# A change to a kernel

A Trainium2 kernel in raw Bass. Each change is traced through the code before it is run; then its result is given, and at the end why.

## The inputs

The reference program's inputs, by name, type and shape:

~~~text
x: float32 [6250, 256]
src: int32 [200000]
dst: int32 [200000]
edge_attr_3: float32 [200000, 3]
L0_gnn_W: float32 [256, 256]
L0_gnn_a_src: float32 [8, 32]
L0_gnn_a_dst: float32 [8, 32]
L0_gnn_edge_W: float32 [256, 3]
L0_gnn_edge_b: float32 [256]
L0_gnn_bias: float32 [256]
L0_ffn_Wr: float32 [256, 8]
L0_ffn_br: float32 [8]
L0_ffn_W1: float32 [8, 256, 512]
L0_ffn_b1: float32 [8, 512]
L0_ffn_W2: float32 [8, 512, 256]
L0_ffn_b2: float32 [8, 256]
L0_ffn_gamma: float32 [256]
L0_ffn_beta: float32 [256]
~~~

## The kernel

This version passes the check below. Parts that the changes do not touch are left out, as marked.

~~~python
from contextlib import ExitStack
import concourse.bass as bass
from concourse import mybir
F32, BF16, I32, U32 = mybir.dt.float32, mybir.dt.bfloat16, mybir.dt.int32, mybir.dt.uint32
ALU, ACT, AX = mybir.AluOpType, mybir.ActivationFunctionType, mybir.AxisListType
P = 128
N, E = 6250, 200000
D, H, HD = 256, 8, 32
EF = 3
FF, NX, TOPK = 512, 8, 2
LN_EPS = 1e-5
CAPACITY = float(-(-N * 5 // (4 * NX)))
BIG = 1e30
ALL_ONES = -1
TILES = -(-N // P)
NT = TILES + TILES % 2
LASTROWS = N - (TILES - 1) * P
NODE_RING = 4
X_PIECES = 4
W = 4
SLOTS = P * W
Q = 16 // W
PAIRS = W // 2
EPP = -(-E // P)
PADS = P * EPP - E
ROWS_MAX = N + E // W + -(-PADS // W)
BLOCKS = -(-ROWS_MAX // P) // Q * Q + (Q if (-(-ROWS_MAX // P)) % Q else 0)
STEPS = BLOCKS // Q
GROUPS = -(-BLOCKS // P)
UNIT = 256
# ... lines 31 to 34 left out
ROW = D + H
TABROW = D + 2 * H
DUMMY = TILES * P
SCRATCH = DUMMY
REC = 2 + EF + 1
SRC_BITS, MOD_BITS, WAY_BITS = 13, 7, 8
# ... lines 41 to 44 left out
KA = 3 * EF
KE = 3 * (KA + 1)
ITEMS = 2 * BLOCKS
ITILES = -(-ITEMS // P)
# ... lines 49 to 56 left out
def merge_moments(nc, dve, stats, halves, moments, made, rows=(0, NT), before=0):
# ... lines 58 to 62 left out
    dve.wait_ge(made, 6 * before + 3)
    nc.vector.tensor_scalar(moments[:, r, 0], halves[:, 0, r], 0.5, None, ALU.mult)
    nc.vector.scalar_tensor_tensor(halves[:, 3, r], halves[:, 1, r], 0.25, halves[:, 1, r], ALU.mult, ALU.mult).then_inc(made, 1)
    dve.wait_ge(made, 6 * before + 4)
# ... lines 67 to 69 left out
class Scope(ExitStack):
    def __init__(self, nc):
        super().__init__()
        self.nc = nc
    def sb(self, name, shape, dt=F32):
        return self.enter_context(self.nc.sbuf_tensor(name, shape, dt))
    def ps(self, name, shape, dt=F32):
# ... lines 77 to 85 stand in the diff
    block = bass.ds(b0, n) if not isinstance(b0, int) else slice(b0, b0 + n)
    nc.sync.dma_start(scr["block_attr"].rearrange("c (b s) -> b c s", s=SLOTS)[block, :, :], parts[0:n, :, :]).then_inc(stored, 16)
class Chain:
    def __init__(self, engine, sem, first=0):
        self.engine, self.sem, self.first, self.n = engine, sem, first, 0
    def link(self, ins):
        self.n += 1
        ins.then_inc(self.sem, 1)
    def wait(self):
        if self.n:
            self.engine.wait_ge(self.sem, self.first + self.n)
def by_unit(v):
    return v.rearrange("p (u s) -> p u s", u=HALVES)
def move_words(nc, x, j, held, to, moved):
    way = 1 << j
    x.wait()
    x.link(nc.vector.tensor_scalar(moved, held, 31 - WAY_AT - j, 31, ALU.logical_shift_left, ALU.arith_shift_right))
    x.wait()
    x.link(nc.vector.scalar_tensor_tensor(to, moved, ALL_ONES, held, ALU.bitwise_xor, ALU.bitwise_and))
    x.wait()
    x.link(nc.vector.copy_predicated(by_unit(to)[:, :, way:], by_unit(moved)[:, :, 0:UNIT - way], by_unit(held)[:, :, 0:UNIT - way]))
def move_attrs(nc, x, j, attrs, moved):
    way = 1 << j
    for f in range(EF):
        v = by_unit(attrs[:, f, :])
        ins = nc.vector.copy_predicated(v[:, :, way:][:, :, ::-1], by_unit(moved)[:, :, 0:UNIT - way][:, :, ::-1],
                                        v[:, :, 0:UNIT - way][:, :, ::-1])
# ... lines 113 to 122 stand in the diff
    x.link(nc.vector.tensor_scalar(near, near, base_mod, None, ALU.subtract))
    x.wait()
    x.link(nc.vector.tensor_scalar(near, near, P - 1, None, ALU.bitwise_and))
# ... lines 126 to 132 stand in the diff
    x.wait()
    x.link(nc.vector.tensor_scalar(flags[:, 1:P], new[:, 1:P], -BIG, None, ALU.mult))
def part_attrs(nc, x, i, attrs, parts):
    of = parts[:, EF * i:EF * (i + 1), :]
    x.wait()
    if i < 2:
        x.link(nc.vector.tensor_copy(of, attrs))
        x.wait()
# ... lines 141 to 143 left out
def prologue(nc, a, scr, keep):
    with Scope(nc) as m:
# ... lines 146 to 150 left out
        rec = m.sb("rec", [P, EPP, REC])
# ... lines 152 to 163 left out
        run_f = m.sb("run_f", [P, GROUPS * HALVES])
        run_i = m.sb("run_i", [P, GROUPS * HALVES], I32)
        slot_at = m.sb("slot_at", [P, HALVES, UNIT])
        row_at, base = keep["row_at"], keep["base"]
# ... lines 168 to 174 stand in the diff
        dummy = m.sb("no_node", [1, TABROW])
        ones = m.sb("ones", [P, P])
        zero = m.sb("zero", [P, ROW])
        stats = m.sb("stats", [P, NT, 6])
# ... lines 179 to 203 left out
        turned, moved = (work[:, 1, i * SLOTS:(i + 1) * SLOTS].bitcast(I32) for i in range(2))
        small = {n: work[:, 1, 2 * SLOTS + i * P:2 * SLOTS + (i + 1) * P] for i, n in enumerate(("near", "ok", "place", "new"))}
# ... lines 206 to 209 left out
        words = rec[:, :, :].rearrange("p e w -> p (e w)")
# ... lines 211 to 214 left out
        rec_i = rec[:, :, :].bitcast(I32)
# ... lines 216 to 230 left out
        block = m.enter_context(nc.Block())
# ... lines 232 to 244 left out
        def _(sp):
# ... lines 246 to 248 left out
            for p0, p1 in ((1, most + 1), (most + 1, whole)):
                before = bass.AP(ids.tensor, p0 * EPP - 1, [[EPP, p1 - p0], [1, EPP + 1]])
# ... lines 251 to 253 left out
            for p0, p1 in ((0, most), (most, whole)):
                sp.dma_start(src_i[p0:p1, :], a["src"][p0 * EPP:p1 * EPP].rearrange("(p e) -> p e", e=EPP)).then_inc(s["src_loaded"], 16)
            sp.dma_start(src_i[whole:P, 0:rest], a["src"][whole * EPP:E].rearrange("(p e) -> p e", p=1)).then_inc(s["src_loaded"], 16)
            for p0, p1 in ((0, most), (most, whole)):
                sp.dma_start(attr[p0:p1, :], flat[p0 * EPP * EF:p1 * EPP * EF].rearrange("(p e) -> p e", p=p1 - p0)).then_inc(s["attr_loaded"], 16)
            sp.dma_start(attr[whole:P, 0:rest * EF], flat[whole * EPP * EF:E * EF].rearrange("(p e) -> p e", p=1)).then_inc(s["attr_loaded"], 16)
# ... lines 260 to 264 left out
            sp.dma_start(bias[:, :], a["gnn_bias"].partition_broadcast(P)).then_inc(s["bias_loaded"], 16)
# ... lines 266 to 268 left out
            sp.dma_start(scr["records"][P * EPP:P * EPP + UNIT, :].rearrange("(p e) w -> p (e w)", p=P), rec_pad[:, :]).then_inc(s["rec_stored"], 16)
            sp.wait_ge(s["attr_copied"], 1)
            sp.wait_ge(s["rec_filled"], 3)
            sp.dma_start(scr["records"][0:P * EPP, :].rearrange("(p e) w -> p (e w)", p=P), words).then_inc(s["rec_stored"], 16)
            sp.wait_ge(s["dummy_made"], 4)
            sp.dma_start(scr["sums"][OUTSCR:SUM_ROWS, :].rearrange("(t p) n -> p t n", p=P),
                         zero[:, :].unsqueeze(1).broadcast_to([P, ITILES, ROW])).then_inc(s["dummy_stored"], 16)
            sp.dma_start(scr["rows"][DUMMY:DUMMY + 1, :], dummy[:, :]).then_inc(s["dummy_stored"], 16)
            def store(t, b, rows=slice(0, P)):
                sp.wait_ge(s["rows_made"], t + 1)
                to = block_of(scr["rows"].rearrange("(t p) n -> t p n", p=P), t)
                sp.dma_start(to[rows, :], out_rows[rows, b, :]).then_inc(s_stored[b], 16)
            node_loop(nc.sync, lambda: None, lambda t, b, turn: store(t, b), NT - 1)
            store(NT - 1, (NT - 1) % NODE_RING, slice(1, P))
# ... lines 283 to 289 stand in the diff
            sp.dma_start(scr["bases"].rearrange("(g p) -> p g", p=P), base_int[:, :], allow_slow_non_contiguous=True).then_inc(s["base_stored"], 16)
# ... lines 291 to 297 stand in the diff
            nc.gpsimd.iota(npos, pattern=[[-1, EPP]], base=0, channel_multiplier=-EPP,
                           allow_small_or_imprecise_dtypes=True).then_inc(s["consts_made"], 1)
            nc.gpsimd.memset(x_all[:, TILES - 1:NT, :], 0.0).then_inc(s["zeros_made"], 1)
            nc.gpsimd.memset(keep["ident"][:, :], 0.0).then_inc(s["ident_made"], 1)
# ... lines 302 to 370 left out
        def _(pe):
# ... lines 372 to 386 left out
                nc.tensor.transpose(p_last, col[:, EPP - 1:EPP], keep["ident"][:, :]).then_inc(s["last_up"], 1)
                pe.wait_ge(s["table"], made + 1)
                nc.tensor.transpose(p_carry, carry_row[0:1, n, 0:P], keep["ident"][0:1, 0:1]).then_inc(s["last_down"], 1)
# ... lines 390 to 398 left out
                    last = nc.tensor.transpose(p_xT[b][:, i, :], xn[:, b, i * P:(i + 1) * P], keep["ident"][:, :])
# ... lines 400 to 407 left out
            def first():
# ... lines 409 to 417 left out
        def _(act):
# ... lines 419 to 454 left out
            def first():
# ... lines 456 to 472 left out
        def _(dve):
# ... lines 474 to 494 left out
            def link(ins):
                count[0] += 1
                ins.then_inc(s["table"], 1)
                dve.wait_ge(s["table"], count[0])
# ... lines 499 to 525 left out
                nc.vector.tensor_scalar(corner[:, i, :], keep["ident"][:, :], slot[:, i * SUB:i * SUB + 1], None, ALU.mult).then_inc(s["corner_made"], 1)
# ... lines 527 to 606 left out
            nc.vector.tensor_copy(keep["item"][:, :, 0], base[:, :]).then_inc(s["based"], 1)
# ... lines 608 to 610 left out
            x.wait()
            nc.vector.memset(firsts[:, 0, 0:1], 0.0).then_inc(s["rows_out"], 1)
            for i in range(3):
                part_attrs(nc, x, i, planes[:, 1:, :], parts)
            x.wait()
            nc.vector.memset(firsts[:, 0, 1:2], 0.0).then_inc(s["attr_made"], 1)
            for g in range(1, GROUPS):
                make_words(x, g, keep["planes"].bitcast(I32)[:, g - 1, 0, :])
            x.wait()
# ... lines 620 to 622 left out
RING = 2
class Step:
    def __init__(self, s):
        self.s = s
    def of(self, i, u):
        self.par = u
        self.turn = i
        return self
    def next(self):
        return Step(self.s + 1).of(self.turn + (1 if self.par else 0), 1 - self.par)
    def prev(self):
# ... lines 634 to 656 stand in the diff
        dots = m.sb("dots", [P, RING, Q, W, H])
        raw = m.sb("raw", [P, Q, W, H])
        full = m.sb("full", [P, Q, W, H])
        score = m.sb("score", [P, Q, W, H])
        row_top = m.sb("row_top", [P, Q, H])
# ... lines 662 to 664 left out
        weighted = m.sb("weighted", [P, Q, W, ROW])
        sums = m.sb("sums", [P, RING, Q, ROW])
# ... lines 667 to 669 left out
        own_end = m.sb("own_end", [ITILES - 1, ITILES - 1])
        item, last_ok = keep["item"], keep["last_ok"]
        item_to = m.sb("item_to", [P, GROUPS])
        item_i = m.sb("item_i", [P, GROUPS, 2], I32)
# ... lines 674 to 683 stand in the diff
        p_turn = m.ps("p_turn", [P, 512])
        p_sum = [m.ps(f"p_sum{i}", [P, 512]) for i in range(2)]
        p_near = p_pick[:, 0:TABROW]
        p_rowT, p_back = p_turn[0:Q * H, 0:P], p_turn[:, 2 * P:2 * P + Q * H]
# ... lines 688 to 694 stand in the diff
        s_win = [m.sem(f"s_win_loaded{i}") for i in range(RING)]
# ... lines 696 to 702 stand in the diff
            for k in range(STEPS - 2):
                body(straight(k))
            last()
        assert STEPS % RING == 0 and Q == 4
        turn = P // Q
        rest = STEPS - RING - 2 - (GROUPS - 1) * turn
        assert rest > 2 and turn % RING == 0
        def base_of(engine, q, b):
            col = keep["base_i"][0:1, q.s * Q + b:q.s * Q + b + 1] if isinstance(q.s, int) else keep["base_i"][0:1, bass.ds(q.s * Q + b, 1)]
# ... lines 712 to 726 stand in the diff
                cols = scr["block_attr"].rearrange("c (n e) -> n c e", e=Q * SLOTS)
                v = block_of(cols, q.s)
                for j in range(3):
                    sp.dma_start(attrT[KA * j:KA * (j + 1), q.par, :, :].rearrange("c q e -> c (q e)"), v).then_inc(s_attr[q.par], 16)
            def load_flags(q):
                if q.since(RING):
                    sp.wait_ge(s["tops"], q.prev().s)
                rows = scr["block_flags"].rearrange("(n q) h r -> n (q h) r", q=Q)
# ... lines 735 to 744 stand in the diff
                    if b == 0 and q.since(RING):
                        sp.wait_ge(s["picked"], Q * q.prev().s)
                    sp.dma_start(win[:, q.par, b, :], scr["rows"][bass.ds(node, P), :]).then_inc(s_win[q.par], 16)
            def store(q):
                sp.wait_ge(s["sums"], Q * q.s + Q)
                rows = scr["sums"][0:BLOCKS * P, :].rearrange("(n q p) e -> n p q e", q=Q, p=P)
# ... lines 751 to 760 stand in the diff
                if q.since(1):
                    store(q.prev())
# ... lines 763 to 769 stand in the diff
                sp.wait_ge(s["items_made"], 3)
                for name, tile in (("items", item), ("item_of", item_i)):
                    sp.dma_start(scr[name].rearrange("(g p) e -> p g e", p=P), tile[:, :, :]).then_inc(s["items_stored"], 16)
            def items_in():
                sp.wait_ge(s["items_stored"], 32)
# ... lines 775 to 788 left out
            for k in range(RING):
                load(straight(k))
            for k in range(RING):
                body(straight(k))
# ... lines 793 to 799 stand in the diff
            for k in range(RING + (GROUPS - 1) * turn, STEPS - 2):
                body(straight(k))
                if k == ITEMS_AT:
                    items_out()
                if k == ITEMS_AT + 2:
                    items_in()
            last()
# ... lines 807 to 815 stand in the diff
                    if b or q.since(1):
                        pool.wait_ge(s["near"], Q * q.s + b)
# ... lines 818 to 824 stand in the diff
                    gather(straight(k))
                early_steps = -(-(ITILES - 1) * P // (2 * Q) // RING) * RING
                assert early_steps <= STEPS - 2 * RING
# ... lines 828 to 830 left out
                for t in range(ITILES - 1):
                    pool.indirect_dma_start(keep["parts"][:, t, :], None, scr["sums"][0:early_steps * Q * P, :],
                                            bass.IndirectOffsetOnAxis(ap=keep["item_of"][:, t:t + 1], axis=0)).then_inc(keep["pool_dma"]["parts"], 16)
            steps(gather, last)
        @block.tensor
        def _(pe):
            def front(q, b):
                n = q.s * Q + b
                some = b or q.since(1)
                if b == 0:
                    pe.wait_ge(s_attr[q.par], 48 * (q.turn + 1))
# ... lines 842 to 849 left out
                if some:
                    pe.wait_ge(s["near"], n)
                if b == 0:
                    pe.wait_ge(s["hotT"], q.s + 1)
                    pe.wait_ge(s_win[q.par], 16 * Q * (q.turn + 1))
                nc.tensor.matmul(p_near, hotT[:, q.par, b, :], win[:, q.par, b, :], start=True, stop=True).then_inc(s["picked"], 1)
            def turn_rows(q):
                pe.wait_ge(s["row_top"], q.s + 1)
                if q.since(1):
                    pe.wait_ge(s["below"], q.s)
                nc.tensor.transpose(p_rowT, row_top[:, :, :].rearrange("p q h -> p (q h)"), keep["ident"][:, :]).then_inc(s["rowT"], 1)
            def turn_back(q):
                pe.wait_ge(s["tops"], q.s + 1)
                nc.tensor.sem_inc(s["waited_by_pe"], 1)
                nc.tensor.transpose(p_back, tops[:, q.par, :], keep["ident"][0:Q * H, 0:Q * H]).then_inc(s["back"], 1)
            def add_up(q, b):
                n = q.s * Q + b
                pe.wait_ge(s["hot"], n + 1)
                pe.wait_ge(s["weighted"], n + 1)
                if b == 0:
                    pe.wait_ge(s["own_weight"], q.s + 1)
                if b > 1 or q.since(1):
                    pe.wait_ge(s["sums"], n - 1)
# ... lines 873 to 881 stand in the diff
                    add_up(before, 2)
                turn_back(q)
                if ahead:
# ... lines 885 to 892 left out
                add_up(q, 1)
            def last():
                body(straight(STEPS - 2), 1)
# ... lines 896 to 901 stand in the diff
            steps(body, last)
        @block.scalar
# ... lines 904 to 926 stand in the diff
                if q.since(RING):
                    before = q.prev()
                    act.wait_ge(s["full"], before.s)
                    act.wait_ge(s["prod"], PAIRS * (Q * (before.s - 1) + b + 1))
                nc.scalar.copy(near[:, q.par, b, :], p_near).then_inc(s["near"], 1)
            def weights(q):
                act.wait_ge(s["below"], q.s + 1)
                if q.since(1):
                    act.wait_ge(s["summed"], Q * q.s)
                of = below[:, :, :, :].rearrange("p q k h -> p (q k) h")
                nc.scalar.activation(p_weight.rearrange("p q k h -> p (q k) h"), of, ACT.Exp).then_inc(s["weight"], 1)
                nc.scalar.activation(weighted[:, :, :, D:ROW].rearrange("p q k h -> p (q k) h"), of, ACT.Exp).then_inc(s["own_weight"], 1)
            def keep_tops(q):
                act.wait_ge(s["tops"], q.s + 1)
                to = keep["tops"][:, q.s, :] if isinstance(q.s, int) else keep["tops"][:, bass.ds(q.s, 1), :].rearrange("p o e -> p (o e)")
                nc.scalar.copy(to, tops[:, q.par, 0:P:P - 1]).then_inc(s["tops_kept"], 1)
            def move_sums(q, b):
                n = q.s * Q + b
                act.wait_ge(s["summed"], n + 1)
                if q.since(RING):
                    act.wait_ge(s_stored[q.par], 16 * q.turn)
                nc.scalar.copy(sums[:, q.par, b, :], p_sum[b % 2][:, 0:ROW]).then_inc(s["sums"], 1)
            def body(q, ahead=2):
                n, before = q.next(), q.prev()
# ... lines 951 to 986 left out
        def _(dve):
# ... lines 988 to 1013 left out
                nc.vector.tensor_reduce(row_top[:, :, :], score[:, :, :, :].rearrange("p q k h -> p q h k"), AX.X, ALU.max).then_inc(s["row_top"], 1)
# ... lines 1015 to 1039 left out
            def body(q, ahead=True):
                n, before = q.next(), q.prev()
# ... lines 1042 to 1058 left out
            def prepare_merge():
                row, col = keep["item_row"], keep["item_col"]
                pairs = row[:, 0:ITEMS].rearrange("p (b e) -> p b e", e=2)
                even_i, own, gain, flags, to = keep["even_i"], keep["own"], keep["gain"], keep["chain_flags"], keep["to"]
# ... lines 1063 to 1068 left out
                nc.vector.memset(keep["at_end"][:, :, :], 0.0).then_inc(s["merge"], 1)
                nc.vector.memset(flags[:, :], -BIG).then_inc(s["merge"], 1)
                dve.wait_ge(s["merge"], 4)
                nc.vector.tensor_tensor(gain[:, 1:BLOCKS], pairs[0:1, 0:BLOCKS - 1, 0], pairs[0:1, 1:BLOCKS, 0], ALU.subtract).then_inc(s["merge"], 1)
                nc.vector.tensor_scalar(even_i[:, :], even_i[:, :], 1, None, ALU.bitwise_and).then_inc(s["merge"], 1)
                nc.vector.tensor_tensor(ends[:, :], col[:, :], keep["item_next"][:, :], ALU.not_equal).then_inc(s["merge"], 1)
                nc.vector.tensor_tensor(away[:, :], keep["item_of"][:, :], own[:, :], ALU.subtract).then_inc(s["merge"], 1)
                nc.vector.tensor_tensor(flags[:, 1:ITEMS], row[0:H, 1:ITEMS], row[0:H, 0:ITEMS - 1], ALU.not_equal).then_inc(s["merge"], 1)
                nc.vector.tensor_tensor(keep["twice"][:, :], pairs[0:H, :, 1], pairs[0:H, :, 0], ALU.is_equal).then_inc(s["merge"], 1)
                ends_of = row[:, 0:(ITILES - 1) * P].rearrange("p (t q) -> p t q", q=P)[:, :, P - 1]
                last_node = ends_of[0:ITILES - 1, :]
                nc.vector.tensor_tensor(own_end[:, :], last_node, keep["ident"][0:ITILES - 1, 0:ITILES - 1], ALU.mult).then_inc(s["merge"], 1)
                for t in range(ITILES - 1):
                    nc.vector.tensor_tensor(keep["at_end"][:, t, t:t + 1], col[:, t:t + 1], ends_of[:, t:t + 1], ALU.is_equal).then_inc(s["merge"], 1)
                n = 11 + ITILES - 1
                dve.wait_ge(s["merge"], n)
                nc.vector.tensor_scalar(gain[:, 1:BLOCKS], gain[:, 1:BLOCKS], float(P), None, ALU.add).then_inc(s["merge"], 1)
                nc.vector.tensor_copy(even[:, :], even_i[:, :]).then_inc(s["merge"], 1)
                nc.vector.tensor_scalar(flags[:, 1:ITEMS], flags[:, 1:ITEMS], -BIG, None, ALU.mult).then_inc(s["merge"], 1)
                nc.vector.tensor_reduce(last_of[:, :], own_end[:, :], AX.X, ALU.add).then_inc(s["merge"], 1)
                for t in range(ITILES):
                    rows = P if t < ITILES - 1 else ITEMS - t * P
                    nc.vector.tensor_scalar(keep["together"][0:rows, t, :], row[0:rows, t * P:(t + 1) * P], col[0:rows, t:t + 1], None, ALU.is_equal).then_inc(s["merge"], 1)
                dve.wait_ge(s["merge"], n + 4 + ITILES)
                nc.vector.tensor_scalar(ends[:, :], ends[:, :], even[:, 0:1], None, ALU.mult).then_inc(s["merge"], 1)
                nc.vector.scalar_tensor_tensor(keep["goes_on"][:, :, :], row[0:ITILES - 1, :].rearrange("o (t p) -> o t p", p=P), last_of[:, 0:1],
                                               spread(keep["later"][:, :], P), ALU.is_equal, ALU.mult).then_inc(s["merge"], 1)
                dve.wait_ge(s["merge"], n + 5 + ITILES)
                nc.vector.tensor_tensor(away[:, :], away[:, :], ends[:, :], ALU.mult).then_inc(s["merge"], 1)
# ... lines 1098 to 1103 stand in the diff
                if k == 0:
                    x.n, x.first = 0, i * EXPANDED
                if k < 2 * WAY_BITS:
                    held, to = (words, turned[:, :]) if k // 2 % 2 == 0 else (turned[:, :], words)
                    if k % 2 == 0:
                        move_words(nc, x, WAY_BITS - 1 - k // 2, held, to, moved[:, :])
                    else:
# ... lines 1111 to 1117 stand in the diff
                elif k == 2 * WAY_BITS + 1:
                    part_attrs(nc, x, 0, attrs, parts)
                elif k == 2 * WAY_BITS + 2:
                    part_attrs(nc, x, 1, attrs, parts)
                    part_attrs(nc, x, 2, attrs, parts)
# ... lines 1123 to 1128 stand in the diff
                nc.vector.tensor_copy(item_i[:, :, 0], keep["row_at"][:, :]).then_inc(s["items_made"], 1)
                y.wait()
                y.link(nc.vector.tensor_tensor(last_new[:, :], item[:, :, 1], item[:, :, 0], ALU.not_equal))
                y.link(nc.vector.tensor_tensor(item_to[:, :], item[:, :, 1], item[:, :, 0], ALU.subtract))
                y.wait()
                y.link(nc.vector.tensor_tensor(last_new[:, :], last_new[:, :], last_ok[:, :], ALU.mult))
                y.wait()
                y.link(nc.vector.tensor_tensor(item_to[:, :], item_to[:, :], last_new[:, :], ALU.mult))
                y.link(nc.vector.tensor_tensor(item[:, :, 1], item[:, :, 1], keep["block_f"][:, :], ALU.add))
                y.wait()
                y.link(nc.vector.tensor_tensor(item_to[:, :], item_to[:, :], keep["row_at"][:, :], ALU.add))
                y.link(nc.vector.tensor_tensor(item[:, :, 1], item[:, :, 1], last_ok[:, :], ALU.mult))
                y.wait()
                nc.vector.tensor_copy(item_i[:, :, 1], item_to[:, :]).then_inc(s["items_made"], 1)
                nc.vector.tensor_tensor(item[:, :, 1], item[:, :, 1], keep["block_f"][:, :], ALU.subtract).then_inc(s["items_made"], 1)
            def last():
# ... lines 1145 to 1147 left out
                for b in range(2, Q):
                    weigh(straight(STEPS - 1), b)
            nc.vector.memset(attrT[:, :, :, :], 1.0).then_inc(s["ones_set"], 1)
            nc.vector.memset(flags[:, :, :], 0.0).then_inc(s["ones_set"], 1)
# ... lines 1152 to 1157 stand in the diff
                body(straight(k))
            for i in range(GROUPS - 1):
                for u in range(turn):
                    body(straight(RING + i * turn + u))
# ... lines 1162 to 1167 left out
def merge_blocks(nc, scr, keep):
    with Scope(nc) as m:
# ... lines 1170 to 1172 left out
        scale = m.sb("item_scale", [H, ITEMS])
# ... lines 1174 to 1194 left out
        rows = lambda t: P if t < ITILES - 1 else last_n
        blocks_in = lambda g: min(P, BLOCKS - g * P)
        block = m.enter_context(nc.Block())
# ... lines 1198 to 1213 left out
        def _(dve):
# ... lines 1215 to 1220 left out
                nc.vector.tensor_scalar(in_row[0:n, g, :], keep["node_at"][0:n, :], keep["base_mod"][0:n, g:g + 1], gains[0:n, g:g + 1],
                                        ALU.is_equal, ALU.mult).then_inc(s["hots"], 1)
            dve.wait_ge(s["tops_in"], 16 * Q)
            odd = flat.rearrange("h (b e) -> h b e", e=2)[:, :, 1]
            flags = keep["chain_flags"]
# ... lines 1226 to 1273 left out
                nc.tensor.transpose(p_scales[0:n, t, :], scale[:, t * P:t * P + n], keep["ident"][0:H, 0:H]).then_inc(s["turned"], 1)
# ... lines 1275 to 1290 left out
                    nc.tensor.matmul(p_past[:, P:P + 1], keep["before"][:, :], past[:, P - 1:P], start=True, stop=True).then_inc(s["carry"], 1)
                if t == 3:
                    pe.wait_ge(s["at_made"], 1)
                    nc.tensor.transpose(p_at[:, :], sum_row[:, :], keep["ident"][0:NT, 0:NT]).then_inc(s["at_up"], 1)
EXP_AT = (3, 17, 24)
INDEX_AT = 22
def epilogue(nc, a, scr, keep, out):
# ... lines 1298 to 1304 left out
    with Scope(nc) as m:
# ... lines 1306 to 1346 left out
        block = m.enter_context(nc.Block())
# ... lines 1348 to 1370 left out
        def _(pool):
# ... lines 1372 to 1377 left out
            for g, (t0, t1) in enumerate(firsts):
                for t in range(t0, min(t1, TILES)):
                    rows = P if t < TILES - 1 else LASTROWS
# ... lines 1381 to 1394 left out
        def _(pe):
            def turn(t, b):
                rows = P if t < TILES - 1 else LASTROWS
# ... lines 1398 to 1401 left out
                    last = nc.tensor.transpose(p_T[b][:, i, :], moe[:, t, i * P:(i + 1) * P], keep["ident"][:, :])
# ... lines 1403 to 1448 left out
        def _(act):
# ... lines 1450 to 1483 left out
            def gelu(j, b, cols=2 * P):
                for n in range(TOPK * hidden):
# ... lines 1486 to 1489 left out
                    nc.scalar.activation(act_h[:, b, n, 0:cols], p_up[n % 4][:, 0:cols], ACT.Gelu,
                                         bias=b1[:, k, f:f + 1]).then_inc(s["act_h"], 1)
# ... lines 1492 to 1549 left out
            def link(ins):
                count[0] += 1
                ins.then_inc(s["small"], 1)
                dve.wait_ge(s["small"], count[0])
# ... lines 1554 to 1570 left out
            link(nc.vector.tensor_tensor(r_["scale"][:, :], r_["q"][:, :], r_["under"][:, :], ALU.add))
# ... lines 1572 to 1638 left out
        "a_dst": "L0_gnn_a_dst", "edge_W": "L0_gnn_edge_W", "edge_b": "L0_gnn_edge_b", "gnn_bias": "L0_gnn_bias",
        "Wr": "L0_ffn_Wr", "br": "L0_ffn_br", "W1": "L0_ffn_W1", "b1": "L0_ffn_b1", "W2": "L0_ffn_W2",
        "b2": "L0_ffn_b2", "gamma": "L0_ffn_gamma", "beta": "L0_ffn_beta"}
def build(nc, a, out):
# ... lines 1643 to 1650 stand in the diff
        pool_dma = {n: m.sem("s_pool_" + n) for n in ("enc_loaded", "enc_moved", "subs", *(f"runs{g}" for g in range(GROUPS)), "parts")}
        acc_loaded = [m.sem(f"s_acc_loaded{g}") for g in range(5)]
        whole = dict(spent=[], pool_dma=pool_dma, acc_loaded=acc_loaded, sum_at=m.sb("sum_at", [P, NT], I32), ident=m.sb("ident", [P, P]), x1=m.sb("x1", [P, NT, D]))
        edge_part(nc, a, scr, whole)
        epilogue(nc, a, scr, whole, out)
def edge_part(nc, a, scr, whole):
    with Scope(nc) as m:
        keep = dict(
            whole, node_at=m.sb("node_at", [P, P]), expander=m.sb("expander", [KE, D], BF16),
            base_i=m.sb("base_i", [1, BLOCKS], I32), tops=m.sb("block_tops", [Q * H, STEPS, 2]),
            base_mod=m.sb("base_mod", [P, GROUPS]), base_tile=m.sb("base_tile", [P, GROUPS]),
            item_row=m.sb("item_row", [P, ITILES * P]), item_col=m.sb("item_col", [P, ITILES]), item_next=m.sb("item_next", [P, ITILES]),
            item_of=m.sb("item_of_in", [P, ITILES], I32), items_loaded=m.sem("s_items_loaded"),
            even_i=m.sb("item_even_i", [P, 1], I32), own=m.sb("item_own", [P, ITILES]), tile_at=m.sb("tile_at", [P, NT]),
            node_id=m.sb("node_id", [P, NT]), before=m.sb("before", [NT, NT]), later=m.sb("later", [ITILES - 1, ITILES]),
# ... lines 1666 to 1671 stand in the diff
        def over_planes(rows, n):
            at_[0] += n
            assert at_[0] <= (GROUPS - 1) * PLANES * SLOTS
# ... lines 1675 to 1698 left out
~~~

## The check

Each version is built for the chip and then run in the instruction-level simulator with its race detector on. The run must end, and the outputs must be finite and agree with the reference within bounds. A version can fail by a data race, a semaphore race, a deadlock, NaN or inf, wrong values, a read of memory that it has not written, or a refusal by the build. The simulator fills memory that was never written with NaN and refuses most reads of bytes that still belong to an earlier tile. The race detector takes semaphore waits and drains, with what follows from them, as order. Queue order serves between TensorE's matmuls and transposes, except in the row-tile case below; on another engine it does not order a compute instruction's write after an earlier compute instruction's read, whatever the distance. It also counts as data races, when nothing orders them, two engines on one PSUM bank and 32-partition quadrant, reads included; two matmuls from different row tiles of one tiling mode into one bank and quadrant; and two Pool instructions in which different Q7 cores both read or both write the same 16 partitions, the cores being counted from each operand's start partition. A wait on an engine's compute instruction covers its earlier compute instructions. Most reads of SBUF or PSUM bytes last written under another tensor's name are refused, padding included.

## Change 1, to the kernel above

~~~diff
--- before.py
+++ after.py
@@ -77,9 +77,8 @@
         return self.enter_context(self.nc.psum_tensor(name, shape, dt))
     def sem(self, name):
         return self.enter_context(self.nc.semaphore(name))
-def store_table(nc, scr, b0, n, ro, flags, places, stored):
+def store_table(nc, scr, b0, n, flags, places, stored):
     block = bass.ds(b0, n) if not isinstance(b0, int) else slice(b0, b0 + n)
-    nc.sync.dma_start(scr["block_rows"][block, :], ro[0:n, :, :].rearrange("p r w -> p (r w)")).then_inc(stored, 16)
     nc.sync.dma_start(scr["block_flags"][block, :, :], flags[0:n, :].unsqueeze(1).broadcast_to([n, H, P])).then_inc(stored, 16)
     nc.sync.dma_start(scr["block_places"][block, :], places[0:n, :]).then_inc(stored, 16)
 def store_attrs(nc, scr, b0, n, parts, stored):
@@ -113,10 +112,12 @@
     x.link(ins)
 def make_rows_of(nc, x, words, base, base_mod, t, ro, flags, item, last_ok):
     x.wait()
-    nc.vector.tensor_scalar(ro[:, :, 0:W].bitcast(I32), words.rearrange("p (r k) -> p r k", k=W), (1 << SRC_BITS) - 1, DUMMY,
-                            ALU.bitwise_and, ALU.bitwise_xor)
+    x.link(nc.vector.tensor_scalar(ro[:, 0:W, :].bitcast(I32), words.rearrange("p (r k) -> p k r", k=W), (1 << SRC_BITS) - 1, DUMMY,
+                                   ALU.bitwise_and, ALU.bitwise_xor))
     heads = words.rearrange("p (r k) -> p r k", k=W)[:, :, 0]
     near, ok, place, new = t["near"][:, :], t["ok"][:, :], t["place"][:, :], t["new"][:, :]
+    x.wait()
+    nc.vector.tensor_copy(ro[:, 0:W, :], ro[:, 0:W, :].bitcast(I32))
     nc.vector.tensor_scalar(ok, heads, float(1 << VALID_AT), None, ALU.is_ge)
     x.link(nc.vector.tensor_scalar(near, heads, SRC_BITS, P - 1, ALU.logical_shift_right, ALU.bitwise_and))
     x.wait()
@@ -126,7 +127,7 @@
     x.wait()
     x.link(nc.vector.scalar_tensor_tensor(place, near, 1.0, ok, ALU.add, ALU.mult))
     x.wait()
-    nc.vector.tensor_scalar(ro[:, :, W], place, -1.0, 1.0, ALU.mult, ALU.add)
+    nc.vector.tensor_scalar(ro[:, W, :], place, -1.0, 1.0, ALU.mult, ALU.add)
     x.link(nc.vector.tensor_tensor(new[:, 1:P], place[:, 1:P], place[:, 0:P - 1], ALU.not_equal))
     nc.vector.tensor_copy(last_ok, ok[:, P - 1:P])
     x.link(nc.vector.tensor_tensor(item, base, place[:, P - 1:P], ALU.add))
@@ -168,7 +169,7 @@
         base_mod, base_tile = keep["base_mod"], keep["base_tile"]
         firsts = m.sb("firsts", [P, 2, GROUPS])
         row = m.sb("first_row", [P, GROUPS])
-        ro = m.sb("ro", [P, P, W + 1])
+        ro = keep["ro"]
         flags = m.sb("flags", [P, P])
         base_int = m.sb("base_int", [P, GROUPS], I32)
         bias = m.sb("bias", [P, D])
@@ -283,7 +284,7 @@
             for b in range(NODE_RING):
                 sp.wait_ge(s_stored[b], 16 * len(range(b, NT, NODE_RING)))
             sp.wait_ge(s["rows_out"], 1)
-            store_table(nc, scr, 0, P, ro, flags, small["place"], s["table_stored"])
+            store_table(nc, scr, 0, P, flags, small["place"], s["table_stored"])
             sp.wait_ge(s["attr_made"], 1)
             store_attrs(nc, scr, 0, P, parts, s["table_stored"])
             sp.wait_ge(s["base_made"], 1)
@@ -291,7 +292,7 @@
             sp.wait_ge(s["base_stored"], 16)
             sp.dma_start(keep["base_i"][:, :], scr["bases"][0:BLOCKS].rearrange("(o n) -> o n", o=1)).then_inc(s["base_loaded"], 16)
             sp.wait_ge(s["base_loaded"], 16)
-            sp.wait_ge(s["table_stored"], 64)
+            sp.wait_ge(s["table_stored"], 48)
             sp.wait_ge(s["dummy_stored"], 32)
         @block.gpsimd
         def _(pool):
@@ -634,23 +635,20 @@
         return Step(self.s - 1).of(self.turn - (0 if self.par else 1), 1 - self.par)
     def since(self, n):
         return not isinstance(self.s, int) or self.s >= n
-EXPANDED = 4 * WAY_BITS + 7 + 5
+EXPANDED = 4 * WAY_BITS + 8 + 5
 STORED_AT, LOADED_AT = 22, P // Q - RING - 2
-ROWS_RING = 4
+TURNED_AT = 2 * WAY_BITS + 3
 ITEMS_AT = RING + (GROUPS - 1) * (P // Q) + 1
 def straight(k):
     return Step(k).of(k // RING, k % RING)
 def edge_loop(nc, a, scr, keep):
     with Scope(nc) as m:
-        rec = m.sb("rec_in", [P, ROWS_RING, Q, W + 1])
-        rec_i = rec[:, :, :, :].bitcast(I32)
         attrT = m.sb("attrT", [KE, RING, Q, SLOTS], BF16)
         flags = m.sb("flags_in", [Q * H, RING, P + 1])
         win = m.sb("win", [P, RING, Q, TABROW])
         src = m.sb("src_in", [P, RING, Q, W, TABROW])
         apart = m.sb("apart", [P, P])
         hot = m.sb("hot", [P, RING, Q, P])
-        places = m.sb("places", [P, RING, Q, P])
         hotT = m.sb("hotT", [P, RING, Q, P])
         near = m.sb("near", [P, RING, Q, TABROW])
         prod = m.sb("prod", [P, W, D])
@@ -674,10 +672,13 @@
         last_new = m.sb("last_new", [P, GROUPS])
         turned = m.sb("l_words_turned", [P, SLOTS], I32)
         moved = m.sb("l_moved", [P, SLOTS], I32)
-        ro = m.sb("l_ro", [P, P, W + 1])
+        ro = keep["ro"]
+        row_src = m.sb("row_src", [P, 2, W, P], I32)
+        row_near = m.sb("row_near", [P, 2, P])
         head_flags = m.sb("l_flags", [P, P])
         parts = m.sb("l_parts", [P, KA, SLOTS], BF16)
-        small = {n: m.sb("l_rows_" + n, [P, P], dt) for n, dt in (("near", I32), ("ok", F32), ("place", F32), ("new", F32))}
+        small = {n: m.sb("l_rows_" + n, [P, P], dt) for n, dt in (("near", I32), ("ok", F32), ("place", F32))}
+        small["new"] = head_flags
         last_of = m.sb("last_of", [ITILES - 1, 1])
         p_enc = [m.ps(f"p_enc{i}", [P, 2, D]) for i in range(4)]
         p_pick = m.ps("p_pick", [P, 512])
@@ -688,7 +689,6 @@
         p_weight = p_turn[:, 3 * P:3 * P + Q * W * H].rearrange("p (q k h) -> p q k h", q=Q, k=W)
         assert Q * W * H <= P
         row_of = lambda v: v.rearrange("p (q h) -> p q h", q=Q)
-        s_rec = [m.sem(f"s_rec_loaded{i}") for i in range(ROWS_RING)]
         s_attr = [m.sem(f"s_attr_loaded{i}") for i in range(RING)]
         s_flags = [m.sem(f"s_flags_loaded{i}") for i in range(RING)]
         s_places = [m.sem(f"s_places_loaded{i}") for i in range(RING)]
@@ -696,7 +696,7 @@
         s_src = [[m.sem(f"s_gathered{i}{q}") for q in range(Q)] for i in range(RING)]
         s_stored = [m.sem(f"s_sums_stored{i}") for i in range(RING)]
         names = """waited_by_pe waited_by_pool ones_set apart hot far hotT picked near enc prod dots raw full score row_top rowT run tops back below
-            weight own_weight weighted merge summed sums tops_kept moved rows_out attr_made table_stored item items_made items_stored""".split()
+            weight own_weight weighted merge summed sums tops_kept moved rows_out rows_up rows_turned attr_made table_stored item items_made items_stored""".split()
         s = {n: m.sem("l_" + n) for n in names}
         block = m.enter_context(nc.Block())
         def steps(body, last):
@@ -712,15 +712,6 @@
             return engine.value_load(col, min_val=0, max_val=SCRATCH)
         @block.sync
         def _(sp):
-            def load_rows(q):
-                if q.s >= ROWS_RING:
-                    before = straight(q.s - ROWS_RING)
-                    for b in range(Q):
-                        sp.wait_ge(s_src[before.par][b], 16 * W * (before.turn + 1))
-                    sp.wait_ge(s["hot"], Q * (before.s + 1))
-                rows = scr["block_rows"].rearrange("(n q) (r w) -> n r q w", q=Q, w=W + 1)
-                v = rows[q.s, :, :, :] if isinstance(q.s, int) else rows[bass.ds(q.s, 1), :, :, :].rearrange("o r q w -> (o r) q w")
-                sp.dma_start(rec[:, q.s % ROWS_RING, :, :], v).then_inc(s_rec[q.s % ROWS_RING], 16)
             def load_attr(q):
                 if q.since(RING):
                     sp.wait_ge(s["enc"], PAIRS * Q * (q.prev().s))
@@ -735,10 +726,10 @@
                 sp.dma_start(flags[:, q.par, 0:P], block_of(rows, q.s)).then_inc(s_flags[q.par], 16)
             def load_places(q):
                 if q.since(RING):
-                    sp.wait_ge(s["hotT"], q.prev().s)
+                    sp.wait_ge(s["picked"], Q * q.prev().s)
                 rows = scr["block_places"].rearrange("(n q) r -> n (q r)", q=Q)
                 v = rows[q.s:q.s + 1, :] if isinstance(q.s, int) else rows[bass.ds(q.s, 1), :]
-                sp.dma_start(places[:, q.par, :, :].rearrange("p q r -> p (q r)"), v.broadcast_to([P, Q * P])).then_inc(s_places[q.par], 16)
+                sp.dma_start(hotT[:, q.par, :, :].rearrange("p q r -> p (q r)"), v.broadcast_to([P, Q * P])).then_inc(s_places[q.par], 16)
             def load_windows(q):
                 for b in range(Q):
                     node = base_of(nc.sync, q, b)
@@ -751,10 +742,9 @@
                 v = rows[q.s, :, :, :] if isinstance(q.s, int) else rows[bass.ds(q.s, 1), :, :, :].rearrange("o p q e -> (o p) q e")
                 sp.dma_start(v, sums[:, q.par, :, :]).then_inc(s_stored[q.par], 16)
             def load(q):
-                load_rows(q)
-                load_places(q)
                 load_attr(q)
                 load_windows(q)
+                load_places(q)
                 load_flags(q)
             def body(q):
                 load(q.next().next())
@@ -763,7 +753,7 @@
             def store_group(i, n):
                 b0 = i * P + P
                 sp.wait_ge(s["rows_out"], i + 1)
-                store_table(nc, scr, b0, n, ro, head_flags, small["place"], s["table_stored"])
+                store_table(nc, scr, b0, n, head_flags, small["place"], s["table_stored"])
                 sp.wait_ge(s["attr_made"], i + 1)
                 store_attrs(nc, scr, b0, n, parts, s["table_stored"])
             def items_out():
@@ -793,7 +783,7 @@
             for i in range(GROUPS - 1):
                 for u in range(turn):
                     if u == LOADED_AT:
-                        sp.wait_ge(s["table_stored"], 64 * (i + 1))
+                        sp.wait_ge(s["table_stored"], 48 * (i + 1))
                     body(straight(RING + i * turn + u))
                     if u == STORED_AT:
                         store_group(i, P)
@@ -807,9 +797,12 @@
         @block.gpsimd
         def _(pool):
             def gather(q):
-                pool.wait_ge(s_rec[q.s % ROWS_RING], 16 * (q.s // ROWS_RING + 1))
-                nc.gpsimd.sem_inc(s["waited_by_pool"], 1)
+                group, first = divmod(q.s, turn)
+                if first == 0:
+                    pool.wait_ge(s["rows_turned"], (W + 1) * (group + 1))
+                    nc.gpsimd.sem_inc(s["waited_by_pool"], 1)
                 for b in range(Q):
+                    at_block = first * Q + b
                     if q.since(RING):
                         pool.wait_ge(s["weighted"], Q * q.prev().prev().s + b + 1)
                         nc.gpsimd.sem_inc(s["waited_by_pool"], 1)
@@ -818,7 +811,7 @@
                         nc.gpsimd.sem_inc(s["waited_by_pool"], 1)
                     for k in range(W):
                         pool.indirect_dma_start(src[:, q.par, b, k, :], None, scr["rows"],
-                                                bass.IndirectOffsetOnAxis(ap=rec_i[:, q.s % ROWS_RING, b, k:k + 1], axis=0)
+                                                bass.IndirectOffsetOnAxis(ap=row_src[:, group % 2, k, at_block:at_block + 1], axis=0)
                                                 ).then_inc(s_src[q.par][b], 16)
             def last():
                 for k in (STEPS - 2, STEPS - 1):
@@ -873,9 +866,18 @@
                 for k in range(W):
                     last = nc.tensor.matmul(p_sum[b % 2][:, 0:ROW], hot[:, q.par, b, :], weighted[:, b, k, :], start=(k == 0), stop=(k == W - 1))
                 last.then_inc(s["summed"], 1)
+            def turn_table(group, k):
+                if group:
+                    pe.wait_ge(s["rows_out"], group)
+                if group or k:
+                    pe.wait_ge(s["rows_turned"], (W + 1) * group + k)
+                nc.tensor.transpose(p_turn[:, P:2 * P], ro[:, k, :], keep["ident"][:, :]).then_inc(s["rows_up"], 1)
             def body(q, ahead=2):
                 n, before = q.next(), q.prev()
                 turn_rows(q)
+                group, u = divmod(q.s - RING, turn)
+                if 0 <= group < GROUPS - 1 and 0 <= u - TURNED_AT <= W:
+                    turn_table(group + 1, u - TURNED_AT)
                 if ahead:
                     front(n, 1)
                 if q.since(1):
@@ -896,6 +898,8 @@
                 body(straight(STEPS - 1), 0)
                 for b in range(2, Q):
                     add_up(straight(STEPS - 1), b)
+            for k in range(W + 1):
+                turn_table(0, k)
             for b in range(Q):
                 front(straight(0), b)
             front(straight(1), 0)
@@ -904,23 +908,22 @@
         def _(act):
             def make_hot(q, b):
                 n = q.s * Q + b
-                if b == 0:
-                    act.wait_ge(s_rec[q.s % ROWS_RING], 16 * (q.s // ROWS_RING + 1))
+                group, at_block = divmod(n, P)
+                if at_block == 0:
+                    act.wait_ge(s["rows_turned"], (W + 1) * (group + 1))
                 if b or q.since(1):
                     act.wait_ge(s["hot"], n)
-                nc.scalar.activation(apart[:, :], keep["node_at"][:, :], ACT.Abs, bias=rec[:, q.s % ROWS_RING, b, W:W + 1]).then_inc(s["apart"], 1)
+                nc.scalar.activation(apart[:, :], keep["node_at"][:, :], ACT.Abs, bias=row_near[:, group % 2, at_block:at_block + 1]).then_inc(s["apart"], 1)
                 act.wait_ge(s["apart"], n + 1)
                 if q.since(RING):
                     act.wait_ge(s["summed"], Q * q.prev().prev().s + b + 1)
                 nc.scalar.activation(hot[:, q.par, b, :], apart[:, :], ACT.Relu, scale=-1.0, bias=1.0).then_inc(s["hot"], 1)
             def make_hotT(q):
                 act.wait_ge(s_places[q.par], 16 * (q.turn + 1))
-                of = places[:, q.par, :, :].rearrange("p q r -> p (q r)")
+                of = hotT[:, q.par, :, :].rearrange("p q r -> p (q r)")
                 nc.scalar.activation(of, of, ACT.Abs, scale=-1.0, bias=keep["after_p"][:, 0:1]).then_inc(s["far"], 1)
                 act.wait_ge(s["far"], q.s + 1)
-                if q.since(RING):
-                    act.wait_ge(s["picked"], Q * q.prev().s)
-                nc.scalar.activation(hotT[:, q.par, :, :].rearrange("p q r -> p (q r)"), of, ACT.Relu, scale=-1.0, bias=1.0).then_inc(s["hotT"], 1)
+                nc.scalar.activation(of, of, ACT.Relu, scale=-1.0, bias=1.0).then_inc(s["hotT"], 1)
             def move_near(q, b):
                 n = q.s * Q + b
                 act.wait_ge(s["picked"], n + 1)
@@ -1098,6 +1101,10 @@
                 dve.wait_ge(s["merge"], n + 7 + ITILES)
                 nc.vector.tensor_tensor(to[:, :], away[:, :], own[:, :], ALU.add).then_inc(s["merge"], 1)
                 dve.wait_ge(s["merge"], n + 8 + ITILES)
+            def keep_turned(group, k):
+                dve.wait_ge(s["rows_up"], (W + 1) * group + k + 1)
+                turned_to = row_src[:, group % 2, k, :] if k < W else row_near[:, group % 2, :]
+                nc.vector.tensor_copy(turned_to, p_turn[:, P:2 * P]).then_inc(s["rows_turned"], 1)
             def expand(i, k):
                 attrs, words = keep["planes"][:, i, 1:PLANES, :], keep["planes"][:, i, 0, :].bitcast(I32)
                 group = lambda v: v[:, i + 1:i + 2]
@@ -1111,7 +1118,7 @@
                         move_attrs(nc, x, WAY_BITS - 1 - k // 2, attrs, moved[:, :])
                 elif k == 2 * WAY_BITS:
                     if i:
-                        dve.wait_ge(s["table_stored"], 64 * i)
+                        dve.wait_ge(s["table_stored"], 48 * i)
                     make_rows_of(nc, x, words, group(keep["base"]), group(keep["base_mod"]), small, ro, head_flags, item[:, i + 1, 1:2], group(last_ok))
                     x.wait()
                     nc.vector.memset(last_new[:, 0:1], 0.0).then_inc(s["rows_out"], 1)
@@ -1123,6 +1130,8 @@
                     x.wait()
                     assert x.n == EXPANDED
                     nc.vector.memset(last_new[:, 1:2], 0.0).then_inc(s["attr_made"], 1)
+                elif 0 <= k - TURNED_AT <= W:
+                    keep_turned(i + 1, k - TURNED_AT)
             def make_items():
                 y = Chain(dve, s["item"])
                 y.link(nc.vector.tensor_scalar(item[:, :, 1], item[:, :, 1], -1.0, None, ALU.add))
@@ -1152,6 +1161,8 @@
             nc.vector.memset(head_flags[:, 0:1], -BIG)
             dve.wait_ge(s["ones_set"], 2)
             x = Chain(dve, s["moved"])
+            for k in range(W + 1):
+                keep_turned(0, k)
             for b in range(Q):
                 front(straight(0), b)
             for k in range(RING):
@@ -1643,8 +1654,7 @@
     def dram(name, shape, dt=F32):
         return nc.dram_tensor("t_" + name, shape, dt, kind="Internal").ap()
     scr = dict(rows=dram("node_rows", (NT * P, TABROW)), slots=dram("edge_slots", (P * SUBS, SUB)),
-               records=dram("edge_records", (P * EPP + UNIT, REC)), block_rows=dram("block_rows", (GROUPS * P, P * (W + 1))),
-               block_flags=dram("block_flags", (GROUPS * P, H, P)), block_places=dram("block_places", (GROUPS * P, P)), block_attr=dram("block_attr", (KA, GROUPS * P * SLOTS), BF16),
+               records=dram("edge_records", (P * EPP + UNIT, REC)), block_flags=dram("block_flags", (GROUPS * P, H, P)), block_places=dram("block_places", (GROUPS * P, P)), block_attr=dram("block_attr", (KA, GROUPS * P * SLOTS), BF16),
                bases=dram("block_bases", (GROUPS * P,), I32),
                items=dram("items", (GROUPS * P, 2)), item_of=dram("item_of", (GROUPS * P, 2), I32), sums=dram("block_sums", (SUM_ROWS, ROW)))
     with Scope(nc) as m:
@@ -1666,6 +1676,7 @@
             to=m.sb("chain_to", [P, ITILES], I32), planes=m.sb("kept_planes", [P, GROUPS - 1, PLANES, SLOTS]),
             row_at=m.sb("row_at", [P, GROUPS]), base=m.sb("base", [P, GROUPS]), block_f=m.sb("block_f", [P, GROUPS]),
             item=m.sb("item", [P, GROUPS, 2]), after_p=m.sb("after_p", [P, 1]), last_ok=m.sb("last_ok", [P, GROUPS]),
+            ro=m.sb("ro", [P, W + 1, P]),
         )
         prologue(nc, a, scr, keep)
         flat, at_ = keep["planes"][:, :, :, :].rearrange("p g f s -> p (g f s)"), [0]
~~~

### Trace

1. Hunks in order.
- `store_table` loses the `block_rows` DMA, so it makes 2 DMAs.
- `make_rows_of` writes `ro` as [P, W+1, P] with a linked integer write, a wait and an in-place copy to fp32.
- The prologue and `edge_loop` take `ro` from `keep`.
- `table_stored` waits go from 64 to 48.
- `EXPANDED` grows by 1, and `TURNED_AT` = 19 is new.
- `rec`, `places`, `l_ro` and `s_rec` go. `row_src` and `row_near` come, and `small["new"]` becomes `head_flags`.
- New semaphores are `rows_up` and `rows_turned`.
- `load_rows` goes, and `load_places` fills `hotT` directly.
- `gather` and `make_hot` read `row_src` and `row_near`.
- PE gains `turn_table`, which writes `p_turn[:, P:2 * P]`. DVE gains `keep_turned`, which reads it.
- DRAM `block_rows` goes.

2. Constants. EPP = 1563, PADS = 64, ROWS_MAX = 6250 + 50000 + 16 = 56266, BLOCKS = 440, STEPS = 110, GROUPS = 4, turn = 32. Groups begin at steps 0, 32, 64 and 96.

3. Counts. `store_table` gives 32 and `store_attrs` gives 16, so 48 per group. The waits are 48 (prologue), `48 * (i + 1)` and `48 * i`, which agree. `EXPANDED`: the only newly linked instruction is the integer write of `ro`, previously unlinked, so 7 becomes 8.

4. `make_rows_of`. Is the in-place copy ordered after the integer write? `x.link(...)` then `x.wait()` stands between them. The copy is unlinked, but the later linked `near` is on DVE, and a wait on it covers the copy. Values are at most 13-bit, exact in fp32. `new` now aliases `head_flags[:, 1:P]`; the final multiply by -BIG follows `x.wait()`, and column 0 keeps its -BIG. The previous store of `head_flags` is covered by the `48 * i` wait ahead of the call.

5. Space in `edge_loop`. Removed: 320 + 4096 + 2560 + 512 = 7488 bytes. Added: `row_src` 4096 + `row_near` 1024 + `ro` in `keep` 2560 = 7680. Growth is 192 bytes. `merge_blocks` gains 2560; its total cannot be formed from the printed lines.

6. `hotT` in place. For load q, the wait `picked >= Q * (q-1)` means every pick of step q-2, the last reader of that slot, has finished. ACT waits for the places DMA, writes `far`, waits for it, then does Relu. Both writes are ordered, and the matmul waits for `hotT`.

7. `row_src` slots. Group 1 goes into slot 1 at steps 21 to 25 and is gathered from step 32, behind `rows_turned >= 10`. Group 2 goes into slot 0 at steps 53 to 57. Group 0's gathers ended at step 31, and DVE has consumed their results, so those offset reads are done. `row_near` slot 0 was last read by ACT for block 127, whose `hot` feeds sums finished well before. The copy from fp32 PSUM to I32 SBUF is a legal VectorE read.

8. `ro` across engines. For group 1, PE waits `rows_out >= 1`, then transposes five planes, each after `rows_turned` reaches 5 + k. DVE waits for `rows_up` 6 to 10. The next write of `ro` comes after all five waits, so the write after read is ordered.

9. Start. `turn_table(0, 0)` has no wait, but `p_turn` has no other user yet. For k = 1 the wait is `rows_turned >= 1`. `turn_rows(0)` waits `row_top >= 1`, a DVE instruction behind all `keep_turned(0, k)`, so the last read is covered.

10. Who else uses that PSUM bank? `p_turn` is [P, 512] fp32, 2048 bytes per partition, one bank. It holds `p_rowT` = `p_turn[0:32, 0:128]`, the new area at columns 128 to 255, `p_back` at 256 to 287, and `p_weight` at 384 to 511. The columns are disjoint, but the Trainium skill's page "PSUM — Partial Sum Buffer" says two engines collide on one bank and 32-partition quadrant even at different addresses. The question is whether each `turn_table` is ordered against every ACT and DVE access to this bank.

11. First loop trip with it: q.s = 21, divmod(19, 32) = (0, 19), k = 0. PE issues in order:
 - `turn_rows(q)`: waits `row_top >= 22` and `below >= 21`, then transposes into `p_rowT` and increments `rowT` to 22.
 - `turn_table(1, 0)`: waits `rows_out >= 1` and `rows_turned >= 5`, then transposes into `p_turn[:, P:2 * P]`, partitions 0 to 127.
 - later `turn_back(q)`: waits `tops >= 22`.
 `rows_out` was incremented at u = 16 (step 18) and `rows_turned` has been 5 since the start. Both are already met, so the table transpose starts right behind the row transpose.

12. The reader of `p_rowT`. The values transposed there must be read from PSUM by ACT or DVE after `rowT` reaches 22 and before `tops` reaches 22. The reading lines are left out, but the `tops` wait in `turn_back` shows that before this change no PE write to the bank fell between `turn_rows` and that read. Now one does. The reader touches partitions 0 to 31, quadrant 0, and the new transpose writes quadrant 0 of the same bank.

13. Could the reader wait on `rows_up` first? The only printed wait on it is in `keep_turned`, reached through `expand` at k = 19. The DVE loop prints `body(straight(RING + i * turn + u))` first; the `expand` call is in the left-out lines behind it. `last()` weighs only b = 2 and 3 after its body, so blocks 0 and 1 are weighed inside `body(q)`. That needs weights, hence `below`, `back` and `tops`, hence the read of `p_rowT`. The read therefore precedes `keep_turned(1, 0)` in DVE order. PE waits for nothing from it, and it waits for nothing from the table transpose. The two accesses are unordered in both directions.

14. A middle and the last trip. q.s = 22, k = 1: `rows_turned >= 6` comes from step 21, so the same gap is open. q.s = 89 (group index 2, u = 23, k = 4): the waits are `rows_out >= 3` and `rows_turned >= 19`, both from earlier steps. All 15 in-loop transposes have the gap. Reads of `p_weight` for the previous step's blocks 2 and 3 may overlap too; their place in DVE's body is left out, and the finding does not need them.

15. `keep_turned` itself. By its turn the step's `back` and `weight` have been consumed, and PE's next write to the bank waits for a later `row_top`. That read is ordered, and the wait cycle is acyclic: PE's table transpose depends only on earlier DVE work.

16. Weighing. Counts, aliases, slots and the startup close. The bank conflict of steps 11 to 13 comes from missing order rather than timing, so a detector that follows waits should report it at step 21, before any output comparison. The remaining doubt is the unseen DVE body and the unseen `expand` call. The forecast is a data race on the `p_turn` bank between PE's table transpose and the read of `p_rowT`.

Verdict before the run: it fails with a data race (chance of passing: 8 in 100).

### Result

The version failed with a data race.

~~~text
PsumBankConflict: PSUM bank conflict (core 0): DVE READ(p_turn) and the earlier PE WRITE(p_turn) both use PSUM bank 5, partitions 0-31, and nothing orders them: the earlier instruction is PE instruction #1035 and engine DVE is only synchronized with PE instructions through #1034.
Prior Instruction I-17254 :  PE Matmult wait:S[l_rows_turned]>=5 out=[dt.float32@p_turn_set+128:[[512, 128], [1, 128]]] in=[dt.float32@ident_set:[[128, 128], [1, 128]], dt.float32@ro_set:[[640, 128], [1, 128]]] start_tensor_calc=True stop_tensor_calc=True is_transpose=True tile_size=(128, 128) tile_position=(0, 0)  update:S[l_rows_up]++1
Current Instruction I-31289 : DVE TensorTensor wait:S[l_rowT]>=22 out=[dt.float32@weighted_set+2112:[[4224, 128], [264, 4], [1, 256]]] in=[dt.float32@src_in_set+2176:[[8704, 128], [272, 4], [1, 256]], dt.float32@p_turn_set+448:[[512, 128], [1, 32], [0, 32]]] op=AluOpType.mult  update:S[l_weighted]++1
~~~

## Trying a fix

Steps 11 and 14: PE #1035, the `turn_table` transpose, follows #1034, the `turn_rows` transpose covered by `rowT` 22. Column 448 is `p_weight`, block 2 of step 20. `turn_back`'s `tops` wait supplies the order; `turn_rows` should additionally wait for `keep_turned`, whose order after step 15 is only likely.

~~~diff
--- before.py
+++ after.py
@@ -855,4 +855,7 @@
                 pe.wait_ge(s["tops"], q.s + 1)
                 nc.tensor.sem_inc(s["waited_by_pe"], 1)
+                group, u = divmod(q.s - RING, turn)
+                if 0 <= group < GROUPS - 1 and 0 <= u - TURNED_AT <= W:
+                    turn_table(group + 1, u - TURNED_AT)
                 nc.tensor.transpose(p_back, tops[:, q.par, :], keep["ident"][0:Q * H, 0:Q * H]).then_inc(s["back"], 1)
             def add_up(q, b):
@@ -875,8 +878,8 @@
             def body(q, ahead=2):
                 n, before = q.next(), q.prev()
+                group, u = divmod(q.s - RING, turn)
+                if 0 <= group < GROUPS - 1 and 0 < u - TURNED_AT <= W + 1:
+                    pe.wait_ge(s["rows_turned"], (W + 1) * (group + 1) + u - TURNED_AT)
                 turn_rows(q)
-                group, u = divmod(q.s - RING, turn)
-                if 0 <= group < GROUPS - 1 and 0 <= u - TURNED_AT <= W:
-                    turn_table(group + 1, u - TURNED_AT)
                 if ahead:
                     front(n, 1)
~~~

Behind the `tops` wait and directly ahead of the `p_back` transpose, the table transpose shares every order that transpose has: earlier bank accesses are finished, later ones wait for `back`. The added wait, 6 to 10 for group 1, holds the next `turn_rows` until `keep_turned` has read. The counts agree and no cycle shows, since the DVE body of one step needs no `rowT` of the next. No space changes; a second hidden fault in left-out lines is the remaining risk. Chance of passing: 80 in 100.

The patched version passed the check.

The run confirms that the order closes the reported conflict; the patched version was not run on a chip. It is a cure: `turn_table` stays, now behind `tops` and ahead of `back`. That later accesses "wait for `back`", and that no cycle shows, were guesses at left-out DVE lines; the pass agrees with both. The `rows_turned` wait was not tested alone; if step 15 is right, it adds no order.

## Why change 1 failed

The rule stands in the check and on the Trainium skill's page "PSUM — Partial Sum Buffer": one bank and one quadrant conflict whatever the columns. Before the change, the next PE write to the bank after `turn_rows` was `turn_back`, behind `tops`. The change put the table transpose between them, behind waits that are already met. The reported read of `p_weight` waits for `rowT`, which `turn_rows` raises, so that wait does not cover the table transpose, and the table transpose does not wait for the read. On a chip, that page gives `PSUM_COLLISION` and wrong read data if the two overlap; the failing version was not run on one.

The trace in hindsight. Steps 10 and 11 decided it. Step 16 forecast "the read of `p_rowT`", but the reported reader is `p_weight`, which step 14 named and set aside: "the finding does not need them". The result settles that doubt for block 2. Step 15's "`back` and `weight` have been consumed" is false for blocks 2 and 3, whose weights DVE reads in the next step; its order for `keep_turned` is not harmed, since those reads are on DVE too. Steps 12 and 13 inferred the `p_rowT` conflict from left-out lines; it is likely but not shown. The counts 48, 7488, 7680 and 15 hold.

To carry over. When a TensorE write is added to a PSUM bank, check for each access by another engine to the same bank and quadrant that semaphore waits, with what follows from them, put it wholly before or wholly after the new write, even if the columns are disjoint. A wait on an earlier PE instruction does not cover a write that is added behind that instruction.
